# Expert phase of the mixture-of-experts layer: the bias selector ring shared by Pool and PE

A Trainium2 kernel in raw Bass, reviewed for correctness before it was run.

## The reference

~~~python
import numpy as np
import jax
import jax.numpy as jnp
def _softmax(x, axis=-1):
    return jax.nn.softmax(x, axis=axis)
def _gelu(x):
    return jax.nn.gelu(x, approximate=True)
def _silu(x):
    return jax.nn.silu(x)
def _sigmoid(x):
    return jax.nn.sigmoid(x)
def _layernorm(x, axis=-1, eps=1e-5):
    m = jnp.mean(x, axis=axis, keepdims=True)
    v = jnp.var(x, axis=axis, keepdims=True)
    return (x - m) / jnp.sqrt(v + eps)
def _scatter_add(tgt, idx, src, axis=0):
    return tgt.at[idx].add(src)
def _segment_sum(src, seg, n):
    return jax.ops.segment_sum(src, seg, n)
kernel_name = 'mk_conv_attn_hybrid_d2_conv_nchw256_356722'
def setup_inputs(seed: int = 0):
    np.random.seed(seed)
    _w = jnp.asarray
    def _rec_inputs():
        import jax
        import jax.numpy as jnp
        _gk = jax.random.key(seed)
        x = -0.0009438 + 1 * jax.random.normal(jax.random.fold_in(_gk, 1), (2, 256, 48, 48), jnp.float32)
        return x
    x = _rec_inputs()
    def _L0_conv_setup():
        import jax, jax.numpy as jnp
        import numpy as np
        def _ln(x, g, b, eps=1e-05):
            m = jnp.mean(x, -1, keepdims=True)
            xc = x - m
            v = jnp.mean(xc * xc, -1, keepdims=True)
            return xc * jax.lax.rsqrt(v + eps) * g + b
        def _ss2d(x, in_W, conv_W, conv_b, x_proj_W, dt_W, dt_b, A_logs, Ds, og, ob, out_W):
            B, H, Wd, _ = x.shape
            Di = in_W.shape[1]
            K = x_proj_W.shape[0]
            R = dt_W.shape[2]
            N = (x_proj_W.shape[1] - R) // 2
            x = x @ in_W
            x = x.transpose(0, 3, 1, 2)
            x = jax.lax.conv_general_dilated(x, conv_W, (1, 1), 'SAME', feature_group_count=Di, dimension_numbers=('NCHW', 'OIHW', 'NCHW'))
            x = jax.nn.silu(x + conv_b[None, :, None, None])
            L = H * Wd
            x0 = x.reshape(B, Di, L)
            x1 = x.transpose(0, 1, 3, 2).reshape(B, Di, L)
            xs = jnp.stack([x0, x1, x0[..., ::-1], x1[..., ::-1]], 1)
            dbl = jnp.einsum('bkdl,kcd->bkcl', xs, x_proj_W)
            dts, Bmat, Cmat = jnp.split(dbl, [R, R + N], axis=2)
            delta = jax.nn.softplus(jnp.einsum('bkrl,kdr->bkdl', dts, dt_W) + dt_b[None, :, :, None])
            A = -jnp.exp(A_logs).reshape(K, Di, N)
            d_t = delta.transpose(3, 0, 1, 2)
            u_t = xs.transpose(3, 0, 1, 2)
            B_t = Bmat.transpose(3, 0, 1, 2)
            C_t = Cmat.transpose(3, 0, 1, 2)
            def step(h, inp):
                d, u, Bv, Cv = inp
                dA = jnp.exp(d[..., None] * A)
                h = h * dA + (d * u)[..., None] * Bv[:, :, None, :]
                return (h, jnp.einsum('bkdn,bkn->bkd', h, Cv))
            h0 = jnp.zeros((B, K, Di, N), x.dtype)
            _, ys = jax.lax.scan(step, h0, (d_t, u_t, B_t, C_t))
            ys = ys.transpose(1, 2, 3, 0)
            ys = ys + xs * Ds.reshape(1, K, Di, 1)
            y = ys[:, 0] + ys[:, 2, :, ::-1]
            y2 = ys[:, 1] + ys[:, 3, :, ::-1]
            y = y + y2.reshape(B, Di, Wd, H).transpose(0, 1, 3, 2).reshape(B, Di, L)
            y = y.reshape(B, Di, H, Wd).transpose(0, 2, 3, 1)
            y = _ln(y, og, ob)
            return y @ out_W
        def _pvm(x, ln_g, ln_b, skip_scale, proj_W, proj_b, in_W, conv_W, conv_b, x_proj_W, dt_W, dt_b, A_logs, Ds, onorm_g, onorm_b, out_W):
            x = x.transpose(0, 2, 3, 1)
            xn = _ln(x, ln_g, ln_b)
            branches = jnp.split(xn, 4, axis=3)
            outs = [_ss2d(xi, in_W, conv_W, conv_b, x_proj_W, dt_W, dt_b, A_logs, Ds, onorm_g, onorm_b, out_W) + skip_scale * xi for xi in branches]
            y = jnp.concatenate(outs, -1)
            y = _ln(y, ln_g, ln_b)
            y = y @ proj_W + proj_b
            return y.transpose(0, 3, 1, 2)
        key = jax.random.key(seed)
        ks = jax.random.split(key, 16)
        B, C, H, W = (2, 256, 48, 48)
        Dm, Di, R, N, K, Co = (C // 4, C // 2, 4, 16, 4, 256)
        dt = jax.random.uniform(ks[10], (K, Di), minval=0.001, maxval=0.1)
        return {'x': jax.random.normal(ks[0], (B, C, H, W), jnp.float32), 'ln_g': jnp.ones((C,), jnp.float32), 'ln_b': jnp.zeros((C,), jnp.float32), 'skip_scale': jnp.ones((1,), jnp.float32), 'proj_W': jax.random.normal(ks[1], (C, Co), jnp.float32) * C ** (-0.5), 'proj_b': jnp.zeros((Co,), jnp.float32), 'in_W': jax.random.normal(ks[2], (Dm, Di), jnp.float32) * Dm ** (-0.5), 'conv_W': jax.random.normal(ks[3], (Di, 1, 3, 3), jnp.float32) * 0.2, 'conv_b': jax.random.normal(ks[4], (Di,), jnp.float32) * 0.02, 'x_proj_W': jax.random.normal(ks[5], (K, R + 2 * N, Di), jnp.float32) * Di ** (-0.5), 'dt_W': jax.random.normal(ks[6], (K, Di, R), jnp.float32) * R ** (-0.5), 'dt_b': dt + jnp.log(-jnp.expm1(-dt)), 'A_logs': jnp.log(jnp.tile(jnp.arange(1, N + 1, dtype=jnp.float32), (K * Di, 1))), 'Ds': jnp.ones((K * Di,), jnp.float32), 'onorm_g': jnp.ones((Di,), jnp.float32), 'onorm_b': jnp.zeros((Di,), jnp.float32), 'out_W': jax.random.normal(ks[7], (Di, Dm), jnp.float32) * Di ** (-0.5)}
    _L0_conv_all = _L0_conv_setup()
    _L0_conv_in = {k: v for k, v in _L0_conv_all.items() if k in ('ln_g', 'ln_b', 'skip_scale', 'proj_W', 'proj_b', 'in_W', 'conv_W', 'conv_b', 'x_proj_W', 'dt_W', 'dt_b', 'A_logs', 'Ds', 'onorm_g', 'onorm_b', 'out_W', )}
    del _L0_conv_all
    def _L1_attn_setup():
        import jax, jax.numpy as jnp
        import numpy as np
        TEMPERATURE = 1.0
        W_BLEND = 0.8
        EPS = 1e-12
        def _l2norm(x):
            n = jnp.sqrt(jnp.sum(x * x, axis=-1, keepdims=True))
            return x / jnp.maximum(n, EPS)
        key = jax.random.key(seed)
        feats = jax.random.normal(key, (4, 2048, 256), dtype=jnp.float32)
        return {'feats': feats}
    _L1_attn_all = _L1_attn_setup()
    _L1_attn_in = {k: v for k, v in _L1_attn_all.items() if k in ()}
    del _L1_attn_all
    def _L1_ffn_setup():
        import jax, jax.numpy as jnp
        import numpy as np
        B, T, D, H, E = (16, 4096, 256, 512, 8)
        key = jax.random.key(seed)
        ks = jax.random.split(key, 5)
        x = jax.random.normal(ks[0], (B, T, D), dtype=jnp.float32)
        gate_w = jax.random.normal(ks[1], (D, E), dtype=jnp.float32) * 0.02
        gate_b = jnp.zeros((E,), dtype=jnp.float32)
        W1 = jax.random.normal(ks[2], (E, D, H), dtype=jnp.float32) * 0.02
        b1 = jnp.zeros((E, H), dtype=jnp.float32)
        W2 = jax.random.normal(ks[3], (E, H, D), dtype=jnp.float32) * 0.02
        b2 = jnp.zeros((E, D), dtype=jnp.float32)
        return {'x': x, 'gate_w': gate_w, 'gate_b': gate_b, 'W1': W1, 'b1': b1, 'W2': W2, 'b2': b2}
    _L1_ffn_all = _L1_ffn_setup()
    _L1_ffn_in = {k: v for k, v in _L1_ffn_all.items() if k in ('gate_w', 'gate_b', 'W1', 'b1', 'W2', 'b2', )}
    del _L1_ffn_all
    return {
        "x": x,
        "L0_conv_ln_g": _L0_conv_in["ln_g"],
        "L0_conv_ln_b": _L0_conv_in["ln_b"],
        "L0_conv_skip_scale": _L0_conv_in["skip_scale"],
        "L0_conv_proj_W": _L0_conv_in["proj_W"],
        "L0_conv_proj_b": _L0_conv_in["proj_b"],
        "L0_conv_in_W": _L0_conv_in["in_W"],
        "L0_conv_conv_W": _L0_conv_in["conv_W"],
        "L0_conv_conv_b": _L0_conv_in["conv_b"],
        "L0_conv_x_proj_W": _L0_conv_in["x_proj_W"],
        "L0_conv_dt_W": _L0_conv_in["dt_W"],
        "L0_conv_dt_b": _L0_conv_in["dt_b"],
        "L0_conv_A_logs": _L0_conv_in["A_logs"],
        "L0_conv_Ds": _L0_conv_in["Ds"],
        "L0_conv_onorm_g": _L0_conv_in["onorm_g"],
        "L0_conv_onorm_b": _L0_conv_in["onorm_b"],
        "L0_conv_out_W": _L0_conv_in["out_W"],
        "L1_ffn_gate_w": _L1_ffn_in["gate_w"],
        "L1_ffn_gate_b": _L1_ffn_in["gate_b"],
        "L1_ffn_W1": _L1_ffn_in["W1"],
        "L1_ffn_b1": _L1_ffn_in["b1"],
        "L1_ffn_W2": _L1_ffn_in["W2"],
        "L1_ffn_b2": _L1_ffn_in["b2"],
    }
def reference(x, L0_conv_ln_g, L0_conv_ln_b, L0_conv_skip_scale, L0_conv_proj_W, L0_conv_proj_b, L0_conv_in_W, L0_conv_conv_W, L0_conv_conv_b, L0_conv_x_proj_W, L0_conv_dt_W, L0_conv_dt_b, L0_conv_A_logs, L0_conv_Ds, L0_conv_onorm_g, L0_conv_onorm_b, L0_conv_out_W, L1_ffn_gate_w, L1_ffn_gate_b, L1_ffn_W1, L1_ffn_b1, L1_ffn_W2, L1_ffn_b2):
    import jax
    import jax.numpy as jnp
    def _L0_conv_ref(x, ln_g, ln_b, skip_scale, proj_W, proj_b, in_W, conv_W, conv_b, x_proj_W, dt_W, dt_b, A_logs, Ds, onorm_g, onorm_b, out_W):
        import jax, jax.numpy as jnp
        import numpy as np
        def _ln(x, g, b, eps=1e-05):
            m = jnp.mean(x, -1, keepdims=True)
            xc = x - m
            v = jnp.mean(xc * xc, -1, keepdims=True)
            return xc * jax.lax.rsqrt(v + eps) * g + b
        def _ss2d(x, in_W, conv_W, conv_b, x_proj_W, dt_W, dt_b, A_logs, Ds, og, ob, out_W):
            B, H, Wd, _ = x.shape
            Di = in_W.shape[1]
            K = x_proj_W.shape[0]
            R = dt_W.shape[2]
            N = (x_proj_W.shape[1] - R) // 2
            x = x @ in_W
            x = x.transpose(0, 3, 1, 2)
            x = jax.lax.conv_general_dilated(x, conv_W, (1, 1), 'SAME', feature_group_count=Di, dimension_numbers=('NCHW', 'OIHW', 'NCHW'))
            x = jax.nn.silu(x + conv_b[None, :, None, None])
            L = H * Wd
            x0 = x.reshape(B, Di, L)
            x1 = x.transpose(0, 1, 3, 2).reshape(B, Di, L)
            xs = jnp.stack([x0, x1, x0[..., ::-1], x1[..., ::-1]], 1)
            dbl = jnp.einsum('bkdl,kcd->bkcl', xs, x_proj_W)
            dts, Bmat, Cmat = jnp.split(dbl, [R, R + N], axis=2)
            delta = jax.nn.softplus(jnp.einsum('bkrl,kdr->bkdl', dts, dt_W) + dt_b[None, :, :, None])
            A = -jnp.exp(A_logs).reshape(K, Di, N)
            d_t = delta.transpose(3, 0, 1, 2)
            u_t = xs.transpose(3, 0, 1, 2)
            B_t = Bmat.transpose(3, 0, 1, 2)
            C_t = Cmat.transpose(3, 0, 1, 2)
            def step(h, inp):
                d, u, Bv, Cv = inp
                dA = jnp.exp(d[..., None] * A)
                h = h * dA + (d * u)[..., None] * Bv[:, :, None, :]
                return (h, jnp.einsum('bkdn,bkn->bkd', h, Cv))
            h0 = jnp.zeros((B, K, Di, N), x.dtype)
            _, ys = jax.lax.scan(step, h0, (d_t, u_t, B_t, C_t))
            ys = ys.transpose(1, 2, 3, 0)
            ys = ys + xs * Ds.reshape(1, K, Di, 1)
            y = ys[:, 0] + ys[:, 2, :, ::-1]
            y2 = ys[:, 1] + ys[:, 3, :, ::-1]
            y = y + y2.reshape(B, Di, Wd, H).transpose(0, 1, 3, 2).reshape(B, Di, L)
            y = y.reshape(B, Di, H, Wd).transpose(0, 2, 3, 1)
            y = _ln(y, og, ob)
            return y @ out_W
        def _pvm(x, ln_g, ln_b, skip_scale, proj_W, proj_b, in_W, conv_W, conv_b, x_proj_W, dt_W, dt_b, A_logs, Ds, onorm_g, onorm_b, out_W):
            x = x.transpose(0, 2, 3, 1)
            xn = _ln(x, ln_g, ln_b)
            branches = jnp.split(xn, 4, axis=3)
            outs = [_ss2d(xi, in_W, conv_W, conv_b, x_proj_W, dt_W, dt_b, A_logs, Ds, onorm_g, onorm_b, out_W) + skip_scale * xi for xi in branches]
            y = jnp.concatenate(outs, -1)
            y = _ln(y, ln_g, ln_b)
            y = y @ proj_W + proj_b
            return y.transpose(0, 3, 1, 2)
        return _pvm(x, ln_g, ln_b, skip_scale, proj_W, proj_b, in_W, conv_W, conv_b, x_proj_W, dt_W, dt_b, A_logs, Ds, onorm_g, onorm_b, out_W)
    def _L1_attn_ref(feats):
        import jax, jax.numpy as jnp
        import numpy as np
        TEMPERATURE = 1.0
        W_BLEND = 0.8
        EPS = 1e-12
        def _l2norm(x):
            n = jnp.sqrt(jnp.sum(x * x, axis=-1, keepdims=True))
            return x / jnp.maximum(n, EPS)
        B, N, C = feats.shape
        f = _l2norm(feats.reshape(B * N, C))
        scores = jnp.matmul(f, f.T) / TEMPERATURE
        attn = jax.nn.softmax(scores, axis=-1)
        feats_att = jnp.matmul(attn, f)
        feats_fcm = f * W_BLEND + feats_att * (1.0 - W_BLEND)
        return _l2norm(feats_fcm.reshape(B, N, C))
    def _L1_ffn_ref(x, gate_w, gate_b, W1, b1, W2, b2):
        import jax, jax.numpy as jnp
        import numpy as np
        B, T, D, H, E = (16, 4096, 256, 512, 8)
        Bb, Tt, Dd = x.shape
        Ee = gate_w.shape[1]
        xf = x.reshape(-1, Dd)
        N = xf.shape[0]
        logits = xf @ gate_w + gate_b
        probs = jax.nn.softmax(logits, axis=-1)
        top2_vals, top2_idx = jax.lax.top_k(probs, 2)
        cw = jnp.zeros((N, Ee), dtype=xf.dtype).at[jnp.arange(N)[:, None], top2_idx].add(top2_vals)
        def step(acc, params):
            w1, bb1, w2, bb2, we = params
            h = jax.nn.gelu(xf @ w1 + bb1, approximate=False)
            y = h @ w2 + bb2
            return (acc + we[:, None] * y, None)
        out, _ = jax.lax.scan(step, jnp.zeros_like(xf), (W1, b1, W2, b2, cw.T))
        return out.reshape(Bb, Tt, Dd)
    def _gn(v, G=32, eps=1e-5):
        B_, C_, H_, W_ = v.shape
        g = v.reshape(B_, G, C_ // G, H_, W_)
        m = jnp.mean(g, axis=(2, 3, 4), keepdims=True)
        s = jnp.var(g, axis=(2, 3, 4), keepdims=True)
        return ((g - m) / jnp.sqrt(s + eps)).reshape(v.shape)
    def _ln_c(v, eps=1e-6):
        m = jnp.mean(v, axis=1, keepdims=True)
        s = jnp.var(v, axis=1, keepdims=True)
        return (v - m) / jnp.sqrt(s + eps)
    def _ln_t(v, eps=1e-5):
        m = jnp.mean(v, axis=-1, keepdims=True)
        s = jnp.var(v, axis=-1, keepdims=True)
        return (v - m) / jnp.sqrt(s + eps)
    def _to_tokens(v):
        B_, C_, H_, W_ = v.shape
        return v.reshape(B_, C_, H_ * W_).transpose(0, 2, 1)
    def _from_tokens(t, like):
        B_, C_, H_, W_ = like.shape
        return t.transpose(0, 2, 1).reshape(B_, C_, H_, W_)
    x = _L0_conv_ref(x, L0_conv_ln_g, L0_conv_ln_b, L0_conv_skip_scale, L0_conv_proj_W, L0_conv_proj_b, L0_conv_in_W, L0_conv_conv_W, L0_conv_conv_b, L0_conv_x_proj_W, L0_conv_dt_W, L0_conv_dt_b, L0_conv_A_logs, L0_conv_Ds, L0_conv_onorm_g, L0_conv_onorm_b, L0_conv_out_W)
    t = _to_tokens(x)
    t = t + _L1_attn_ref(_ln_t(t))
    t = t + _L1_ffn_ref(_ln_t(t), L1_ffn_gate_w, L1_ffn_gate_b, L1_ffn_W1, L1_ffn_b1, L1_ffn_W2, L1_ffn_b2)
    x = _from_tokens(t, x)
    return x
_drawn_inputs = setup_inputs
def setup_inputs(seed=0):
    import zlib
    import numpy as np
    out = dict(_drawn_inputs(seed))
    spreads = {'L0_conv_ln_g': (1.0, 0.2),
     'L0_conv_ln_b': (0.0, 0.1),
     'L0_conv_proj_b': (0.0, 0.1),
     'L0_conv_Ds': (1.0, 0.6),
     'L0_conv_onorm_g': (1.0, 0.2),
     'L0_conv_onorm_b': (0.0, 0.1),
     'L1_ffn_gate_b': (0.0, 0.666),
     'L1_ffn_b1': (0.0, 0.8),
     'L1_ffn_b2': (0.0, 0.364)}
    factors = {'L0_conv_x_proj_W': 4.426,
     'L0_conv_dt_W': 8.0,
     'L0_conv_dt_b': 8.0,
     'L0_conv_A_logs': 6.862,
     'L1_ffn_W1': 3.347,
     'L1_ffn_W2': 3.122}
    for name, (base, spread) in spreads.items():
        noise = np.random.default_rng([zlib.crc32(name.encode()), seed]).standard_normal(out[name].shape)
        drawn = base * np.exp(spread * noise) if base else spread * noise
        out[name] = jnp.asarray(drawn.astype(out[name].dtype))
    for name, factor in factors.items():
        out[name] = (out[name] * factor).astype(out[name].dtype)
    return out
~~~

## The kernel before

This version failed with a data race:

~~~text
RaceCondition: Single-core race (core 0)
READ(moe_sel0) without proper synchronization with prior op WRITE(moe_sel0) which is Pool instruction #2504, but this READ is only synchronized with Pool instructions through #2502.
Prior Instruction I-25788 :  PL TensorCopy wait:S[moe_up_done]>=1 out=[dt.float32r@moe_sel0_set:[[128, 40], [1, 128]]] in=[dt.float32@keep_sel_set+2:[[79, 40], [0, 128]]]  update:S[moe_sel_done]++1
Current Instruction I-26718 :  PE Matmult out=[dt.float32@moe_ps_y0_set:[[512, 128], [1, 256]]] in=[dt.float32r@keep_rows_set+512:[[768, 40], [1, 256]], dt.float32r@moe_sel0_set:[[128, 40], [1, 128]]] start_tensor_calc=True stop_tensor_calc=False tile_size=(64, 128) tile_position=(0, 0) 
~~~

Parts that the change does not touch are left out, as marked.

~~~python
import math
from contextlib import ExitStack
import concourse.bass as bass
from concourse import mybir
F32 = mybir.dt.float32
BF16 = mybir.dt.bfloat16
F32R = mybir.dt.float32r
U32 = mybir.dt.uint32
I32 = mybir.dt.int32
ALU = mybir.AluOpType
ACT = mybir.ActivationFunctionType
AX = mybir.AxisListType
B, C, H, W = 2, 256, 48, 48
L = H * W
NT = B * L
BR = 4
U = B * BR
DM = C // BR
D = 128
K = 4
R, N = 4, 16
WC = 768
NCH = L // WC
HW_ = WC // 2
STEPS = K * NCH
PAIRS = 2
SOFT = (4, 12)
WARM = (1, 3, 6, 8, 10, 13, 15)
HARD = tuple(n for n in range(N) if n not in SOFT + WARM)
NB = WC // 128
FLIP, HEAT = 10, 2
TT = 384
NTT = NT // TT
TPI = L // TT
KB = NT // 128
E, HF = 8, 512
HB = HF // 128
TILES = 2 * NT // 128 + E - 1
FAR = 8192
BROWS = 40
ROUND = 8388608.0
class Space:
    def __init__(self, nc, ctx, tag):
        self.nc, self.ctx, self.tag = nc, ctx, tag
    def sb(self, name, shape, dt=F32):
        return self.ctx.enter_context(self.nc.sbuf_tensor(f"{self.tag}_{name}", shape, dt))
    def ps(self, name, shape, dt=F32):
        return self.ctx.enter_context(self.nc.psum_tensor(f"{self.tag}_{name}", shape, dt))
    def sem(self, name):
        return self.nc.alloc_semaphore(f"{self.tag}_{name}")
# ... lines 51 to 147 left out
def norm_phase(nc, tag, src, dst, keep):
    LN = 6
    with ExitStack() as ctx:
# ... lines 151 to 161 left out
        STEP = 8
# ... lines 163 to 194 left out
        def _(dve):
            with dve.Fori(0, NTT // LN) as i:
                for ln in range(LN):
                    dve.wait_ge(link[ln], i * STEP + 2)
                    mean = ps_m[:, ln, 0:TT].unsqueeze(1).to_broadcast([128, 2, TT])
                    dve.tensor_tensor(xc[:, ln, :, :], x[:, ln, :, :], mean, ALU.subtract).then_inc(link[ln], 1)
                for ln in range(LN):
                    dve.wait_ge(link[ln], i * STEP + 7)
                    inv = rs[:, ln, :].unsqueeze(1).to_broadcast([128, 2, TT])
                    dve.tensor_tensor(xc[:, ln, :, :], xc[:, ln, :, :], inv, ALU.mult).then_inc(link[ln], 1)
        @block.scalar
# ... lines 206 to 227 left out
def delta_phase(nc, P, keep):
    with ExitStack() as ctx:
# ... lines 230 to 232 left out
        xt = [s.sb(f"xt{i}", [128, L]) for i in range(2)]
        ring = lambda name: [s.sb(f"{name}{i}", [128, WC]) for i in range(3)]
        mag, pos, lg, dm = ring("mag"), ring("pos"), ring("lg"), ring("dm")
        dd = [s.sb(f"dd{i}", [128, 2, WC]) for i in range(3)]
        bc = [s.sb(f"bc{i}", [4 * N, L]) for i in range(2)]
# ... lines 238 to 252 left out
        UP = U // 2
        Q = STEPS
# ... lines 255 to 298 left out
        def _(pe):
            def convolve(unit, k, t):
# ... lines 301 to 303 left out
                for dy in range(3):
                    rows = slice(r0 + dy, r0 + dy + TT // W)
                    pe.matmul(o, keep["w_pair"][:, dy, :], pad[:, k, rows, 0:W], start=dy == 0, stop=False)
                    mm = pe.matmul(o, keep["w_one"][:, dy, :], pad[0:64, k, rows, 2:W + 2], start=False, stop=dy == 2)
                mm.then_inc(c_full, 1)
            def pair(i, last):
# ... lines 310 to 452 left out
def scan_phase(nc, P, keep):
    with ExitStack() as ctx:
        s = Space(nc, ctx, "scan")
        ring = lambda name, n, shape=(128, WC), dt=F32: [s.sb(f"{name}{i}", list(shape), dt) for i in range(n)]
        CR, SR, PR, HR, DR, WR = 6, 2, 3, 6, 4, 2
        dd = ring("dd", 2, (128, 2, WC))
        cut = ring("cut", 2, dt=F32R)
        c_rep, b_rep = ring("c_rep", CR), ring("b_rep", SR)
        da, bu = ring("da", DR), ring("bu", SR)
        rows = ring("rows", 2, (N, WC))
        du_t = ring("du_t", 2, (128, WC + NB * N))
        warm = ring("warm", WR, (128, NB, 128))
        h, hc, y = ring("h", N), ring("hc", HR), ring("y", 2)
        ps_p = [s.ps(f"ps_p{i}", [128, 1024]) for i in range(PR)]
        ps_y = s.ps("ps_y", [128, 1024])
# ... lines 468 to 474 left out
        STEP = STEPS
        TILES = STEP * N
        NH, NS, NW = STEP * len(HARD), STEP * len(SOFT), STEP * len(WARM)
# ... lines 478 to 487 left out
        AHEAD, BEHIND, EARLY = 3, 8, 5
        block = ctx.enter_context(nc.Block())
        @block.sync
        def _(sp):
            def load_step(u, st, tile0):
# ... lines 493 to 496 left out
                sp.dma_start(cut[st % 2][0:2 * N, :].bitcast(F32), P["cut"][u, k, :, :, cn * WC:cn * WC + WC].rearrange("a n l -> (a n) l")).then_inc(dd_here[st % 2], 16)
                sp.dma_start(rows[st % 2][:, :], P["bc"][u, k, 0, :, cn * WC:cn * WC + WC]).then_inc(dd_here[st % 2], 16)
            def store(u, st):
                k, cn, _, _ = steps[st]
# ... lines 501 to 508 left out
            def unit(u, first, last):
                for t in range(TILES):
# ... lines 511 to 513 left out
                    if first and st == 0 and n == 0:
                        for q in range(2):
                            kk, cc, _, _ = steps[q]
                            sp.dma_start(dd[q][:, :, :], P["dd"][u, kk, cc]).then_inc(dd_here[q], 16)
                            sp.dma_start(cut[q][0:2 * N, :].bitcast(F32), P["cut"][u, kk, :, :, cc * WC:cc * WC + WC].rearrange("a n l -> (a n) l")).then_inc(dd_here[q], 16)
                            sp.dma_start(rows[q][:, :], P["bc"][u, kk, 0, :, cc * WC:cc * WC + WC]).then_inc(dd_here[q], 16)
                    if n == 8 and not (first and st == 0):
                        nxt = st + 1
# ... lines 522 to 556 left out
        def _(pe):
# ... lines 558 to 565 left out
            def flip(u, st, at, first, last):
# ... lines 567 to 571 left out
                for b in range(NB):
                    mm = pe.transpose(o[:, WC + b * N:WC + b * N + N], rows[st % 2][:, b * 128:b * 128 + 128], keep["ident"][0:N, 0:N])
                mm.then_inc(flip_full, 1)
            def spread(u, t, first, last):
# ... lines 576 to 770 left out
def merge_phase(nc, P, keep):
    LN = 6
    LAST = 13
    with ExitStack() as ctx:
# ... lines 775 to 787 left out
        TL = TPI // LN
        PU = TL * LAST
# ... lines 790 to 887 left out
def project_phase(nc, P, keep, f_hi, f_lo):
    LN = 3
    LAST = 17
    with ExitStack() as ctx:
# ... lines 892 to 902 left out
        at = lambda x, i, ln: x[:, :, bass.ds(i * (LN * TT) + ln * TT, TT)]
        both = lambda x: x.unsqueeze(1).to_broadcast([128, 2, TT])
        @block.sync
        def _(sp):
# ... lines 907 to 1063 left out
def blend_phase(nc, P, keep, f_hi, f_lo, o_t, den):
    LN = 3
    LAST = 19
    with ExitStack() as ctx:
# ... lines 1068 to 1080 left out
        at = lambda x, i, ln: x[:, :, bass.ds(i * (LN * TT) + ln * TT, TT)]
        both = lambda x: x.unsqueeze(1).to_broadcast([128, 2, TT])
        BL = TT // 128
        @block.sync
# ... lines 1085 to 1097 left out
        def _(dve):
# ... lines 1099 to 1106 left out
            with dve.Fori(0, NTT // LN) as i:
                for ln in range(LN):
                    dve.wait_ge(link[ln], i * LAST + 1)
                    w = den_w[:, bass.ds(i * (LN * BL) + ln * BL, BL)].unsqueeze(2).to_broadcast([128, BL, 128])
                    eye = keep["ident"][:, :].unsqueeze(1).to_broadcast([128, BL, 128])
                    dve.tensor_tensor(dg[:, ln, :, :], eye, w, ALU.mult).then_inc(link[ln], 1)
                for ln in range(LN):
# ... lines 1114 to 1180 left out
def gate_phase(nc, P, w, keep, xl, we):
    with ExitStack() as ctx:
        s = Space(nc, ctx, "gate")
        raw = [s.sb(f"raw{i}", [128, 2 * HF]) for i in range(2)]
        rows = s.sb("rows", [BROWS, HF + C])
        gw = s.sb("gw", [128, 2, E])
        gb = s.sb("gb", [128, E])
# ... lines 1188 to 1223 left out
        for e in range(E):
            srcs.append((w["W1"][e].rearrange("(h p) n -> p h n", h=2), 2, we["w1_hi"][:, e * 2 * HF:(e + 1) * 2 * HF], we["w1_lo"][:, e * 2 * HF:(e + 1) * 2 * HF]))
            srcs.append((w["W2"][e].rearrange("(h p) n -> p h n", h=HB), HB, we["w2_hi"][:, e * HB * C:(e + 1) * HB * C], we["w2_lo"][:, e * HB * C:(e + 1) * HB * C]))
        PAIRS_T = KB // 2
        JC = 2 * KB
        block = ctx.enter_context(nc.Block())
        wide = lambda x: x.to_broadcast([128, KB, E])
        @block.sync
        def _(sp):
            sp.dma_start(gw[:, :, :], w["gate_w"].rearrange("(h p) e -> p h e", h=2)).then_inc(loaded, 16)
            sp.dma_start(gb[:, :], w["gate_b"].partition_broadcast(128)).then_inc(loaded, 16)
            sp.wait_ge(zeroed, 1)
            sp.dma_start(P["xt"][0:1, :], rows[E:E + 1, 0:C]).then_inc(zero_out, 16)
            for at in (0, 32):
                sp.dma_start(rows[at:at + E, 0:HF], w["b1"]).then_inc(rows_here, 16)
                sp.dma_start(rows[at:at + E, HF:HF + C], w["b2"]).then_inc(rows_here, 16)
            def weights(n):
                src, parts, _, _ = srcs[n]
# ... lines 1242 to 1253 left out
        def _(pool):
            pool.memset(rows[:, :], 0.0).then_inc(zeroed, 1)
            pool.memset(tri[:, :], 1.0).then_inc(const_done, 1)
            pool.memset(mask[:, :, :, :], 1.0).then_inc(const_done, 1)
# ... lines 1258 to 1295 left out
        @block.scalar
        def _(act):
            def cut(n):
                _, parts, hi, _ = srcs[n]
                act.wait_ge(raw_here[n % 2], 16 * (n // 2 + 1))
                act.activation(hi, raw[n % 2][:, :], ACT.Copy).then_inc(hi_cut, 1)
            def move(n):
                act.wait_ge(turned, n + 1)
                if n >= 2:
                    act.wait_ge(stored[n % 2], 16 * (n // 2))
                act.activation(xt[n % 2][:, :, :].rearrange("p a c -> p (a c)"), ps_t[n % 2][:, :], ACT.Copy).then_inc(moved, 1)
            act.wait_ge(rows_here, 64)
            act.activation(we["rows"][:, :], rows[:, :], ACT.Copy).then_inc(rows_cut, 1)
            for n in range(2 * E):
                cut(n)
            act.wait_ge(step_done, 3)
            act.activation(dif[:, :, :], dif[:, :, :], ACT.Exp).then_inc(ex_done, 1)
            act.activation(ex2[:, :, :], dif2[:, :, :], ACT.Exp).then_inc(ex_done, 1)
            for n in range(PAIRS_T):
                move(n)
        @block.vector
        def _(dve):
            dve.wait_ge(rows_cut, 1)
            dve.tensor_tensor(we["rows"][32:32 + E, :], rows[32:32 + E, :], we["rows"][32:32 + E, :].bitcast(F32), ALU.subtract)
            dve.wait_ge(count_full, 1)
            dve.tensor_copy(row[:, :], ps_r[:, 0, 0:1]).then_inc(one_done, 1)
            dve.wait_ge(gate_full, 1)
            logits = ps_g[:, 0:KB * E].rearrange("p (j e) -> p j e", e=E)
            dve.tensor_tensor(lg[:, :, :], logits, gb[:, :].unsqueeze(1).to_broadcast([128, KB, E]), ALU.add).then_inc(step_done, 1)
            dve.wait_ge(step_done, 1)
            for j in range(KB):
                last = dve.max(top[:, j, :], lg[:, j, :])
            last.then_inc(step_done, 1)
            dve.wait_ge(step_done, 2)
            dve.tensor_tensor(dif[:, :, :], lg[:, :, :], wide(top[:, :, 0:1]), ALU.subtract)
            dve.tensor_tensor(dif2[:, :, :], top[:, :, 0:2], top[:, :, 0:1].to_broadcast([128, KB, 2]), ALU.subtract).then_inc(step_done, 1)
            for j in range(KB):
                last = dve.max_index(idx[:, j, :], top[:, j, :], lg[:, j, :])
            last.then_inc(step_done, 1)
            dve.wait_ge(step_done, 4)
            dve.tensor_copy(pick[:, :, :], idx[:, :, 0:2]).then_inc(step_done, 1)
            dve.wait_ge(step_done, 5)
            dve.wait_ge(const_done, 5)
            eight = iota[:, 0:E].unsqueeze(1).to_broadcast([128, KB, E])
            for c in range(2):
                dve.tensor_tensor(one[:, c, :, :], eight, wide(pick[:, :, c:c + 1]), ALU.is_equal).then_inc(one_done, 1)
            dve.wait_ge(one_done, 3)
            c_at = lambda n: iota[:, 0:n]
            dve.tensor_scalar(part[:, :], row[:, :], 32.0, 32.0, ALU.is_ge, ALU.mult).then_inc(step_done, 1)
            for c in range(2):
                at = iota[:, 0:KB]
                dve.tensor_scalar(ident[:, c, :], at, 128.0, float(1 + FAR * c), ALU.mult, ALU.add)
            dve.tensor_scalar(spare[:, :], iota[:, 0:TILES], 128.0, float(2 * FAR), ALU.mult, ALU.add).then_inc(step_done, 1)
            dve.wait_ge(step_done, 7)
            dve.tensor_tensor(part[:, :], row[:, :], part[:, :], ALU.subtract).then_inc(step_done, 1)
            dve.tensor_scalar(ident[:, :, :], ident[:, :, :], row[:, 0:1], None, ALU.add)
            dve.tensor_scalar(spare[:, :], spare[:, :], row[:, 0:1], None, ALU.add)
            dve.wait_ge(count_full, 2)
            for c in range(2):
                last = dve.tensor_copy(tot[:, :, c, :], ps_c[:, c, 0:KB * E].rearrange("p (j e) -> p e j", e=E))
            last.then_inc(rank_done, 1)
            dve.wait_ge(rank_done, 1)
            flat = lambda x: x[:, :, :, :].rearrange("p e c j -> p (e c j)")
            dve.tensor_tensor_scan(flat(run), flat(mask), flat(tot), 0.0, ALU.mult, ALU.add).then_inc(rank_done, 1)
            dve.wait_ge(rank_done, 2)
            dve.tensor_scalar(num[:, :], run[:, :, 1, KB - 1], 1.0 / 128, 127.0 / 128 - 127.0 / 256, ALU.mult, ALU.add).then_inc(rank_done, 1)
            dve.tensor_tensor(tot[:, :, :, :], run[:, :, :, :], tot[:, :, :, :], ALU.subtract)
            dve.wait_ge(rank_done, 3)
            dve.tensor_scalar(num[:, :], num[:, :], ROUND, -ROUND, ALU.add, ALU.add).then_inc(rank_done, 1)
            dve.wait_ge(rank_done, 4)
            dve.tensor_tensor_scan(cum[:, :], keep["ones"][:, 0:E], num[:, :], 0.0, ALU.mult, ALU.add).then_inc(rank_done, 1)
            dve.wait_ge(rank_done, 5)
            dve.tensor_tensor(base[:, :], cum[:, :], num[:, :], ALU.subtract).then_inc(rank_done, 1)
            dve.tensor_tensor(past[:, :, :], iota[:, 0:TILES].unsqueeze(2).to_broadcast([128, TILES, E]),
                              cum[:, :].unsqueeze(1).to_broadcast([128, TILES, E]), ALU.is_ge)
            dve.wait_ge(rank_done, 6)
            dve.tensor_scalar(base[:, :], base[:, :], 128.0, None, ALU.mult).then_inc(rank_done, 1)
            dve.wait_ge(rank_done, 7)
            dve.tensor_tensor(tot[:, :, :, :].rearrange("p e c j -> p e (c j)"), tot[:, :, :, :].rearrange("p e c j -> p e (c j)"),
                              base[:, :].unsqueeze(2).to_broadcast([128, E, JC]), ALU.add).then_inc(rank_done, 1)
            dve.tensor_reduce(own[:, :], past[:, :, :], AX.X, ALU.add)
            dve.wait_ge(rank_done, 8)
            for c in range(2):
                v = tot[:, :, c, :].rearrange("p e j -> p j e")
                last = dve.tensor_tensor(v, v, ps_r[:, c, 0:KB * E].rearrange("p (j e) -> p j e", e=E), ALU.add)
            last.then_inc(rank_done, 1)
            dve.wait_ge(rank_done, 9)
            for c in range(2):
                v = tot[:, :, c, :].rearrange("p e j -> p j e")
                last = dve.tensor_tensor(one[:, c, :, :], one[:, c, :, :], v, ALU.mult)
            last.then_inc(rank_done, 1)
            dve.wait_ge(rank_done, 10)
            dve.tensor_reduce(slot[:, :], one[:, :, :, :].rearrange("p c j e -> p (c j) e"), AX.X, ALU.add).then_inc(rank_done, 1)
            dve.wait_ge(rank_done, 11)
            dve.tensor_scalar(qt[:, :], slot[:, :], 1.0 / 128, -127.0 / 256, ALU.mult, ALU.add).then_inc(rank_done, 1)
            dve.wait_ge(rank_done, 12)
            dve.tensor_scalar(qt[:, :], qt[:, :], ROUND, -ROUND, ALU.add, ALU.add).then_inc(rank_done, 1)
            dve.wait_ge(rank_done, 13)
            dve.scalar_tensor_tensor(rt[:, :], qt[:, :], -128.0, slot[:, :], ALU.mult, ALU.add).then_inc(rank_done, 1)
            dve.wait_ge(rank_done, 14)
            name = ident[:, :, :].rearrange("p c j -> p (c j)")
            for n in range(JC):
                if n >= 2:
                    dve.wait_ge(listed, n - 1)
                dve.tensor_scalar(hot_r[n % 2][:, :], iota[:, :], rt[:, n:n + 1], None, ALU.is_equal).then_inc(hot_done, 1)
                dve.tensor_scalar(hot_q[n % 2][:, :], iota[:, 0:TILES], qt[:, n:n + 1], name[:, n:n + 1], ALU.is_equal, ALU.mult).then_inc(hot_done, 1)
            dve.tensor_scalar(own[:, :], own[:, :], float(E - 1), None, ALU.min).then_inc(out_done, 1)
            dve.wait_ge(out_done, 1)
            dve.tensor_copy(we["own"][:, :], own[0:1, :])
            dve.tensor_scalar(we["sel"][:, :], own[0:BROWS, :], part[0:BROWS, 0:1], None, ALU.is_equal)
            dve.wait_ge(ex_done, 2)
            dve.tensor_reduce(sm[:, :, :], dif[:, :, :], AX.X, ALU.add).then_inc(out_done, 1)
            dve.wait_ge(out_done, 2)
            dve.reciprocal(inv[:, :, :], sm[:, :, :]).then_inc(out_done, 1)
            dve.wait_ge(out_done, 3)
            dve.tensor_tensor(we["v"][:, :, :], ex2[:, :, :], inv[:, :, :].to_broadcast([128, KB, 2]), ALU.mult)
            dve.wait_ge(listed, JC)
            dve.tensor_copy(ids[:, :], ps_i[:, 0:TILES]).then_inc(out_done, 1)
            dve.wait_ge(out_done, 4)
            dve.tensor_scalar(far[:, :], ids[:, :], float(FAR), -float(FAR), ALU.is_ge, ALU.mult).then_inc(out_done, 1)
            dve.wait_ge(out_done, 5)
            dve.tensor_tensor(far[:, :], far[:, :], ids[:, :], ALU.add).then_inc(out_done, 1)
            dve.scalar_tensor_tensor(spare[:, :], ids[:, :], 0.0, spare[:, :], ALU.is_equal, ALU.mult).then_inc(out_done, 1)
            dve.wait_ge(out_done, 7)
            dve.tensor_tensor(ids[:, :], ids[:, :], spare[:, :], ALU.add).then_inc(out_done, 1)
            dve.tensor_copy(we["from"][:, :], far[:, :])
            dve.wait_ge(out_done, 8)
            dve.tensor_copy(we["to"][:, :], ids[:, :])
def expert_phase(nc, P, keep, acc, we, out):
    with ExitStack() as ctx:
        s = Space(nc, ctx, "moe")
        ring = lambda name, n, shape, dt=F32: [s.sb(f"{name}{i}", shape, dt) for i in range(n)]
        XR, YR = 3, 3
        xg, yo = ring("xg", XR, [128, C]), ring("yo", YR, [128, C])
        x_hi, x_lo = ring("x_hi", 2, [128, 2, 128], F32R), ring("x_lo", 2, [128, 2, 128], F32R)
        sel = ring("sel", 2, [BROWS, 128], F32R)
        g = ring("g", 2, [128, HF])
        h_hi, h_lo = ring("h_hi", 2, [128, HB, 128], F32R), ring("h_lo", 2, [128, HB, 128], F32R)
        yb = ring("yb", 2, [128, 2, TT // 128, C])
        ps_x, ps_h, ps_t, ps_y = ([s.ps(f"{n}{i}", [128, 512]) for i in range(2)] for n in ("ps_x", "ps_h", "ps_t", "ps_y"))
        came = [s.sem(f"came{i}") for i in range(XR)]
        sent = [s.sem(f"sent{i}") for i in range(YR)]
        x_turned, xh_done, xl_done, up_done, g_done, h_turned, hh_done, hl_done, down_done, y_moved, sel_done = (
            s.sem(n) for n in ("x_turned", "xh_done", "xl_done", "up_done", "g_done", "h_turned", "hh_done", "hl_done", "down_done", "y_moved", "sel_done"))
        acc_here, out_gone = s.sem("acc_here"), s.sem("out_gone")
        y_here = [s.sem("y_here0"), s.sem("y_here1")]
        first_done, both_done, back_done, out_done = (s.sem(n) for n in ("first_done", "both_done", "back_done", "out_done"))
        BL = TT // 128
        block = ctx.enter_context(nc.Block())
        ov = out.rearrange("b (h p) y x -> b p h (y x)", h=2)
        @block.gpsimd
        def _(pool):
            def gather(i):
                if i >= XR:
                    pool.wait_ge(x_turned, i - XR + 1)
                pool.indirect_dma_start(xg[i % XR][:, :], None, P["xt"], bass.IndirectOffsetOnAxis(we["from"][:, i:i + 1], 0)).then_inc(came[i % XR], 16)
            def choose(i):
                if i >= 2:
                    pool.wait_ge(up_done, i - 1)
                pool.tensor_copy(sel[i % 2][:, :], we["sel"][:, i:i + 1].to_broadcast([BROWS, 128])).then_inc(sel_done, 1)
            def scatter(i):
                pool.wait_ge(y_moved, i + 1)
                pool.indirect_dma_start(P["y2"], bass.IndirectOffsetOnAxis(we["to"][:, i:i + 1], 0), yo[i % YR][:, :], None).then_inc(sent[i % YR], 16)
            for i in range(2):
                gather(i)
            choose(0)
            for i in range(TILES):
                if i + 2 < TILES:
                    gather(i + 2)
                if i + 1 < TILES:
                    choose(i + 1)
                if i >= 2:
                    scatter(i - 2)
            scatter(TILES - 2)
            scatter(TILES - 1)
        @block.sync
        def _(sp):
            for t in range(NTT):
                sp.dma_start(acc[:, :, t * TT:t * TT + TT], P["x2"][t]).then_inc(acc_here, 16)
            for k in range(YR):
                sp.wait_ge(sent[k], 16 * ((TILES + YR - 1 - k) // YR))
            def load(t):
                if t >= 2:
                    sp.wait_ge(both_done, BL * (t - 1))
                for c in range(2):
                    at = 1 + FAR * c + t * TT
                    sp.dma_start(yb[t % 2][:, c, :, :], P["y2"][at:at + TT, :].rearrange("(a p) n -> p a n", p=128)).then_inc(y_here[t % 2], 16)
            load(0)
            for t in range(NTT):
                if t + 1 < NTT:
                    load(t + 1)
                sp.wait_ge(out_done, t + 1)
                b, n = divmod(t, TPI)
                sp.dma_start(ov[b, :, :, n * TT:n * TT + TT], acc[:, :, t * TT:t * TT + TT]).then_inc(out_gone, 16)
            sp.wait_ge(out_gone, 16 * NTT)
        @block.tensor
        def _(pe):
            def turn_x(i):
                pe.wait_ge(came[i % XR], 16 * (i // XR + 1))
                if i >= 2:
                    pe.wait_ge(xl_done, i - 1)
                for h in range(2):
                    mm = pe.transpose(ps_x[i % 2][:, h * 128:h * 128 + 128], xg[i % XR][:, h * 128:h * 128 + 128], keep["ident"][:, :])
                mm.then_inc(x_turned, 1)
            def up(i, e):
                pe.wait_ge(sel_done, i + 1)
                if i >= 2:
                    pe.wait_ge(g_done, i - 1)
                o = ps_h[i % 2][:, :]
                pe.matmul(o, sel[i % 2][:, :], we["rows"][:, 0:HF], start=True, stop=False)
                pe.wait_ge(xl_done, i + 1)
                for h in range(2):
                    w_hi = we["w1_hi"][:, bass.ds(e * (2 * HF) + h * HF, HF)]
                    w_lo = we["w1_lo"][:, bass.ds(e * (2 * HF) + h * HF, HF)]
                    pe.matmul(o, x_hi[i % 2][:, h, :], w_lo, start=False, stop=False)
                    pe.matmul(o, x_lo[i % 2][:, h, :], w_hi, start=False, stop=False)
                    mm = pe.matmul(o, x_hi[i % 2][:, h, :], w_hi, start=False, stop=h == 1)
                mm.then_inc(up_done, 1)
            def turn_h(i):
                pe.wait_ge(g_done, i + 1)
                if i >= 2:
                    pe.wait_ge(hl_done, i - 1)
                for b in range(HB):
                    mm = pe.transpose(ps_t[i % 2][:, b * 128:b * 128 + 128], g[i % 2][:, b * 128:b * 128 + 128], keep["ident"][:, :])
                mm.then_inc(h_turned, 1)
            def down(i, e):
                if i >= 2:
                    pe.wait_ge(y_moved, i - 1)
                o = ps_y[i % 2][:, 0:C]
                pe.matmul(o, sel[i % 2][:, :], we["rows"][:, HF:HF + C], start=True, stop=False)
                pe.wait_ge(hl_done, i + 1)
                for b in range(HB):
                    w_hi = we["w2_hi"][:, bass.ds(e * (HB * C) + b * C, C)]
                    w_lo = we["w2_lo"][:, bass.ds(e * (HB * C) + b * C, C)]
                    pe.matmul(o, h_hi[i % 2][:, b, :], w_lo, start=False, stop=False)
                    pe.matmul(o, h_lo[i % 2][:, b, :], w_hi, start=False, stop=False)
                    mm = pe.matmul(o, h_hi[i % 2][:, b, :], w_hi, start=False, stop=b == HB - 1)
                mm.then_inc(down_done, 1)
            turn_x(0)
            before = None
            for i in range(TILES):
                e = pe.value_load(we["own"][0:1, i:i + 1], min_val=0, max_val=E - 1)
                up(i, e)
                if i + 1 < TILES:
                    turn_x(i + 1)
                if i:
                    down(i - 1, before)
                turn_h(i)
                before = e
            down(TILES - 1, before)
            for t in range(NTT):
                pe.wait_ge(both_done, BL * t + BL)
                if t >= 2:
                    pe.wait_ge(out_done, t - 1)
                for h in range(2):
                    o = (ps_x if h == 0 else ps_h)[t % 2]
                    for a in range(BL):
                        mm = pe.transpose(o[:, a * 128:a * 128 + 128], yb[t % 2][:, 0, a, h * 128:h * 128 + 128], keep["ident"][:, :])
                mm.then_inc(back_done, 1)
        @block.scalar
        def _(act):
            def cut_x(i):
                act.wait_ge(x_turned, i + 1)
                if i >= 2:
                    act.wait_ge(up_done, i - 1)
                act.activation(x_hi[i % 2][:, :, :].rearrange("p a b -> p (a b)"), ps_x[i % 2][:, 0:C], ACT.Copy).then_inc(xh_done, 1)
            cut_x(0)
            for i in range(TILES):
                act.wait_ge(up_done, i + 1)
                if i >= 2:
                    act.wait_ge(h_turned, i - 1)
                act.activation(g[i % 2][:, :], ps_h[i % 2][:, :], ACT.Gelu).then_inc(g_done, 1)
                if i + 1 < TILES:
                    cut_x(i + 1)
                act.wait_ge(h_turned, i + 1)
                if i >= 2:
                    act.wait_ge(down_done, i - 1)
                act.activation(h_hi[i % 2][:, :, :].rearrange("p a b -> p (a b)"), ps_t[i % 2][:, :], ACT.Copy).then_inc(hh_done, 1)
            for t in range(NTT):
                act.wait_ge(y_here[t % 2], 32 * (t // 2 + 1))
                for a in range(BL):
                    v = yb[t % 2][:, 0, a, :]
                    act.activation(v, v, ACT.Identity, scale=we["v"][:, t * BL + a, 0:1]).then_inc(first_done, 1)
        @block.vector
        def _(dve):
            def cut_x(i):
                dve.wait_ge(xh_done, i + 1)
                v = lambda x: x[:, :, :].rearrange("p a b -> p (a b)")
                dve.tensor_tensor(v(x_lo[i % 2]), ps_x[i % 2][:, 0:C], v(x_hi[i % 2]).bitcast(F32), ALU.subtract).then_inc(xl_done, 1)
            def move_y(i):
                dve.wait_ge(down_done, i + 1)
                if i >= YR:
                    dve.wait_ge(sent[i % YR], 16 * (i // YR))
                dve.tensor_copy(yo[i % YR][:, :], ps_y[i % 2][:, 0:C]).then_inc(y_moved, 1)
            cut_x(0)
            for i in range(TILES):
                if i + 1 < TILES:
                    cut_x(i + 1)
                if i:
                    move_y(i - 1)
                dve.wait_ge(hh_done, i + 1)
                v = lambda x: x[:, :, :].rearrange("p a b -> p (a b)")
                dve.tensor_tensor(v(h_lo[i % 2]), ps_t[i % 2][:, :], v(h_hi[i % 2]).bitcast(F32), ALU.subtract).then_inc(hl_done, 1)
            move_y(TILES - 1)
            def join(t):
                for a in range(BL):
                    dve.wait_ge(first_done, BL * t + a + 1)
                    v = yb[t % 2][:, 0, a, :]
                    dve.scalar_tensor_tensor(v, yb[t % 2][:, 1, a, :], we["v"][:, t * BL + a, 1:2], v, ALU.mult, ALU.add).then_inc(both_done, 1)
            def add(t):
                dve.wait_ge(acc_here, 16 * NTT)
                dve.wait_ge(back_done, t + 1)
                for h in range(2):
                    v = acc[:, h, t * TT:t * TT + TT]
                    last = dve.tensor_tensor(v, v, (ps_x if h == 0 else ps_h)[t % 2][:, 0:TT], ALU.add)
                last.then_inc(out_done, 1)
            join(0)
            for t in range(NTT):
                if t + 1 < NTT:
                    join(t + 1)
                add(t)
def conv_attn_hybrid_kernel(nc, x, w0, w1, out):
    dram = lambda name, shape, dt=F32: nc.dram_tensor(name, shape, dt).ap()
    P = {
        "xn": dram("xn_dram", (B, C, L)),
        "xs": dram("xs_dram", (U, 128, L)),
        "dd": dram("dd_dram", (U, K, NCH, 128, 2, WC)),
        "bc": dram("bc_dram", (U, K, 2, N, L)),
        "cut": dram("cut_dram", (U, K, 2, N, L)),
        "y": dram("y_dram", (U, K, NCH, 128, WC)),
        "z": dram("z_dram", (B, C, L)),
        "zn": dram("zn_dram", (B, C, L)),
        "x1": dram("x1_dram", (NTT, 128, 2, TT)),
        "x2": dram("x2_dram", (NTT, 128, 2, TT)),
        "xt": dram("xt_dram", (1 + NT, C)),
        "y2": dram("y2_dram", (2 * FAR + 1 + TILES * 128, C)),
    }
    with ExitStack() as ctx:
        s = Space(nc, ctx, "keep")
        shapes = {
            "ident": [128, 128], "ones_c": [128, 128], "ones": [128, 128], "eps": [128, 1], "ln_2_20": [128, 1],
            "ln_g": [128, 2], "ln_b": [128, 2], "proj_b": [128, 2], "proj_W": [128, 2, C],
        }
        scan_shapes = {
            "ones_d": [128, 128], "a_neg": [D, K, N],
            "w_eff": [128, K, D], "w_bc": [128, PAIRS, 4 * N], "w_pair": [128, 3, D], "w_one": [DM, 3, D],
            "dt_b": [D, K], "conv_b": [D, 1], "onorm_g": [D, 1], "onorm_b": [D, 1], "out_W": [D, DM], "d_sum": [D, 1],
            "skip": [DM, 1],
        }
        keep = {name: s.sb(name, shape) for name, shape in shapes.items()}
        with nc.cleanup_on_exit(), ExitStack() as mamba:
            m = Space(nc, mamba, "layer0")
            keep |= {name: m.sb(name, shape) for name, shape in scan_shapes.items()}
            keep["b_sel"] = m.sb("b_sel", [128, N, 128], F32R)
            setup_phase(nc, P, w0, keep)
            norm_phase(nc, "norm0", x.rearrange("b c y x -> b c (y x)"), P["xn"], keep)
            delta_phase(nc, P, keep)
            scan_phase(nc, P, keep)
            merge_phase(nc, P, keep)
        norm_phase(nc, "norm1", P["z"], P["zn"], keep)
        o_t = s.sb("o_t", [128, 2, NT])
        with ExitStack() as attn:
            f_hi, f_lo = (attn.enter_context(nc.sbuf_tensor(n, [128, 2, NT], F32R)) for n in ("f_hi", "f_lo"))
            den = attn.enter_context(nc.sbuf_tensor("den", [128, KB, NTT], F32))
            project_phase(nc, P, keep, f_hi, f_lo)
            attention_phase(nc, keep, f_hi, f_lo, o_t, den)
            blend_phase(nc, P, keep, f_hi, f_lo, o_t, den)
        we = {n: s.sb(n, [128, E * 2 * HF], F32R) for n in ("w1_hi", "w1_lo")}
        we |= {n: s.sb(n, [128, E * HB * C], F32R) for n in ("w2_hi", "w2_lo")}
        we["rows"], we["sel"] = s.sb("rows", [BROWS, HF + C], F32R), s.sb("sel", [BROWS, TILES])
        we["v"], we["own"] = s.sb("v", [128, KB, 2]), s.sb("own", [1, TILES], I32)
        we["from"], we["to"] = s.sb("from", [128, TILES], I32), s.sb("to", [128, TILES], I32)
        gate_phase(nc, P, w1, keep, o_t, we)
        expert_phase(nc, P, keep, o_t, we, out)
_L0 = ["ln_g", "ln_b", "skip_scale", "proj_W", "proj_b", "in_W", "conv_W", "conv_b", "x_proj_W", "dt_W", "dt_b",
       "A_logs", "Ds", "onorm_g", "onorm_b", "out_W"]
_L1 = ["gate_w", "gate_b", "W1", "b1", "W2", "b2"]
def kernel(**inputs):
# ... lines 1674 to 1678 left out
    for name, value in inputs.items():
        a = _np.ascontiguousarray(value)
        arrays[f"in_{name}"] = a
        args[name] = nc.dram_tensor(f"in_{name}", a.shape, mybir.dt.from_np(a.dtype), kind="ExternalInput").ap()
    out = nc.dram_tensor("out_x", (B, C, H, W), F32, kind="ExternalOutput").ap()
# ... lines 1684 to 1687 left out
~~~

## The change

Each expert tile picks its bias rows with a selector `sel`, which Pool writes and PE reads in both the up and the down projection. The selector ring grows from two buffers to three. Pool now reuses a buffer only after the down projection that last read it has finished, so Pool can still prepare selectors ahead of PE while both reads of a buffer are covered.

~~~diff
--- before.py
+++ after.py
@@ -1427,9 +1427,9 @@
         ring = lambda name, n, shape, dt=F32: [s.sb(f"{name}{i}", shape, dt) for i in range(n)]
         XR, YR = 3, 3
         xg, yo = ring("xg", XR, [128, C]), ring("yo", YR, [128, C])
         x_hi, x_lo = ring("x_hi", 2, [128, 2, 128], F32R), ring("x_lo", 2, [128, 2, 128], F32R)
-        sel = ring("sel", 2, [BROWS, 128], F32R)
+        sel = ring("sel", 3, [BROWS, 128], F32R)
         g = ring("g", 2, [128, HF])
         h_hi, h_lo = ring("h_hi", 2, [128, HB, 128], F32R), ring("h_lo", 2, [128, HB, 128], F32R)
         yb = ring("yb", 2, [128, 2, TT // 128, C])
         ps_x, ps_h, ps_t, ps_y = ([s.ps(f"{n}{i}", [128, 512]) for i in range(2)] for n in ("ps_x", "ps_h", "ps_t", "ps_y"))
@@ -1449,11 +1449,11 @@
                 if i >= XR:
                     pool.wait_ge(x_turned, i - XR + 1)
                 pool.indirect_dma_start(xg[i % XR][:, :], None, P["xt"], bass.IndirectOffsetOnAxis(we["from"][:, i:i + 1], 0)).then_inc(came[i % XR], 16)
             def choose(i):
-                if i >= 2:
-                    pool.wait_ge(up_done, i - 1)
-                pool.tensor_copy(sel[i % 2][:, :], we["sel"][:, i:i + 1].to_broadcast([BROWS, 128])).then_inc(sel_done, 1)
+                if i >= 3:
+                    pool.wait_ge(down_done, i - 2)
+                pool.tensor_copy(sel[i % 3][:, :], we["sel"][:, i:i + 1].to_broadcast([BROWS, 128])).then_inc(sel_done, 1)
             def scatter(i):
                 pool.wait_ge(y_moved, i + 1)
                 pool.indirect_dma_start(P["y2"], bass.IndirectOffsetOnAxis(we["to"][:, i:i + 1], 0), yo[i % YR][:, :], None).then_inc(sent[i % YR], 16)
             for i in range(2):
@@ -1501,9 +1501,9 @@
                 pe.wait_ge(sel_done, i + 1)
                 if i >= 2:
                     pe.wait_ge(g_done, i - 1)
                 o = ps_h[i % 2][:, :]
-                pe.matmul(o, sel[i % 2][:, :], we["rows"][:, 0:HF], start=True, stop=False)
+                pe.matmul(o, sel[i % 3][:, :], we["rows"][:, 0:HF], start=True, stop=False)
                 pe.wait_ge(xl_done, i + 1)
                 for h in range(2):
                     w_hi = we["w1_hi"][:, bass.ds(e * (2 * HF) + h * HF, HF)]
                     w_lo = we["w1_lo"][:, bass.ds(e * (2 * HF) + h * HF, HF)]
@@ -1521,9 +1521,9 @@
             def down(i, e):
                 if i >= 2:
                     pe.wait_ge(y_moved, i - 1)
                 o = ps_y[i % 2][:, 0:C]
-                pe.matmul(o, sel[i % 2][:, :], we["rows"][:, HF:HF + C], start=True, stop=False)
+                pe.matmul(o, sel[i % 3][:, :], we["rows"][:, HF:HF + C], start=True, stop=False)
                 pe.wait_ge(hl_done, i + 1)
                 for b in range(HB):
                     w_hi = we["w2_hi"][:, bass.ds(e * (HB * C) + b * C, C)]
                     w_lo = we["w2_lo"][:, bass.ds(e * (HB * C) + b * C, C)]
~~~

## The check

The check is the build for the chip, then a run in the instruction-level simulator with its race detector on. The run must end, and the outputs must be finite and agree with the reference within bounds. The ways it can end:

A. it passes
B. a data race: two accesses to the same memory (SBUF, PSUM or DRAM) that nothing orders, a PSUM bank conflict among them
C. a semaphore race: a wait that different increments can meet, or an increment or clear that is not ordered with a wait and can change what the wait sees
D. deadlock or hang: instructions wait on each other for ever, whether the build finds the cycle, the simulator stops, or the run times out
E. NaN or inf turns up in an output or on the way
F. wrong values: finite, but they differ from the reference by more than the check allows
G. a read of memory that was never written or still holds another tile's data, or an access out of bounds
H. the build refuses the kernel: no space, an operand or instruction that the hardware rules do not allow, or a check of the builder such as low-precision accumulation
I. the chip stops the program with an error

## The review, before the run

**The changed ring.** `choose(i)` writes `sel[i % 3]`, last read by `up(i-3)` and `down(i-3)`. `pool.wait_ge(down_done, i - 2)` means that `down(0..i-3)` are complete. PE runs `up(i-3)` before `down(i-3)`, so both reads are covered. In the other direction, `up(i)` waits `sel_done >= i + 1`. `down(i)` comes later on the same engine, and `choose(i+3)` cannot start before it. All three index sites use `% 3`. The reported race is closed.

**Deadlock.** `choose(i)` sits in Pool trip i-1 and needs `down(i-3)`, which is in PE trip i-2. That trip needs `choose(i-2)` and `gather(i-1)`, both earlier on Pool. `gather(i+1)` needs `turn_x(i-2)`, and `scatter(i-4)` needs `move_y(i-4)`. All of these point backward, so there is no cycle.

**Space.** One more selector costs 512 B per partition.
- Kept tensors and expert weights take about 176.2 KB (decimal), of which `o_t` is 36,864 B and the four weight tensors 131,072 B.
- The expert rings take 36,352 B, for a total near 212.6 KB.
- The Trainium skill's SBUF page gives about 208 KiB usable, which is 212,992 B. It fits, but narrowly.

**Other expert buffers, found safe.**
- `xg`: `x_turned` guards reuse, with one gather in flight per `came` semaphore.
- `x_hi`/`x_lo`: `up_done >= i-1`, then `xh_done`, then `xl_done`.
- `g`, `h_hi`, `h_lo`: `h_turned`, `down_done` and `hh_done` order reuse.
- `yo`: `sent[i % YR] >= 16 * (i // YR)`. The final waits equal the number of scatters per slot over 79 tiles.
- PSUM: eight full-bank tensors. ACT reads before DVE through `xh_done`/`hh_done`, and PE returns only after `xl_done`, `g_done`, `hl_done`, `y_moved` or, for the back transposes from `t = 2`, `out_done`.
- `yb`: sync passes `out_done` before the reload, which covers the back transposes.

**Scatter into `y2`.** Up to three indirect writes are in flight. Their rows are distinct: token rows, or spare rows at `2*FAR + 128*tile + p`. Only a detector that charges each indirect write with the whole tensor would object.

**Routing numerics: the least trusted place.** The earlier run stopped at the first reuse of `sel`, so the routing results had not yet reached an output. `qt` should be floor(slot/128). It is computed as `slot/128 - 127/256`, then `tensor_scalar(qt, qt, ROUND, -ROUND, ALU.add, ALU.add)` with `ROUND = 8388608.0` = 2^23.

That constant is sure to round to an integer only for arguments at or above zero, because just below 2^23 the fp32 spacing is 0.5. Slots start at 0, because `base` of the first expert is 0.
- Slot 0 gives -0.49609. The sum 8388607.5039 rounds to 8388607.5, so `qt` = -0.5.
- Slot 31 gives -0.2539, which also yields -0.5.
- Slot 32 gives -0.2461, which yields 0.

So slots 0 to 31 get `qt` = -0.5. The count `num` uses the same trick safely, since its argument is at least 0.496.

For these slots `rt = slot - 128*qt` becomes 64 to 95. In `hot_q`, `iota == -0.5` never matches, so nothing is listed. Rows 0 to 31 of tile 0 then keep id 0: they gather the zero row and scatter to spare rows.

The corresponding rows `1 + FAR*c + token` of `y2` are never written; no clearing of `y2` is visible. `load(t)` nevertheless reads every token row for both choices. Unwritten DRAM is NaN in the simulator. The `ACT.Identity` scale or the `scalar_tensor_tensor` join keeps it NaN, and the back transpose and `add` carry it into `acc` and the output.

The change does not touch this. With the race gone, the run should get through the expert loop and reach it. A cleared `y2` would give finite wrong values instead.

Chances: A 6%, B 11%, C 2%, D 2%, E 60%, F 8%, G 6%, H 4%, I 1%.

Forecast: E

## The result

The version produced NaN or inf.

~~~text
NonfiniteError: y2_dram has 512 nan elements, 0.5208333333333333%
~~~

## The repair

A later version passed the same check. Against the failing version:

~~~diff
--- before.py
+++ after.py
@@ -32,19 +32,19 @@
 TT = 384
 NTT = NT // TT
 TPI = L // TT
 KB = NT // 128
 E, HF = 8, 512
 HB = HF // 128
 TILES = 2 * NT // 128 + E - 1
 FAR = 8192
 BROWS = 40
-ROUND = 8388608.0
+ROUND = 12582912.0
 class Space:
     def __init__(self, nc, ctx, tag):
         self.nc, self.ctx, self.tag = nc, ctx, tag
     def sb(self, name, shape, dt=F32):
         return self.ctx.enter_context(self.nc.sbuf_tensor(f"{self.tag}_{name}", shape, dt))
     def ps(self, name, shape, dt=F32):
         return self.ctx.enter_context(self.nc.psum_tensor(f"{self.tag}_{name}", shape, dt))
     def sem(self, name):
         return self.nc.alloc_semaphore(f"{self.tag}_{name}")
~~~

## Why

**The fault.** The cause lies outside the diff, in `ROUND = 8388608.0` and this line of the gate phase:

`dve.tensor_scalar(qt[:, :], qt[:, :], ROUND, -ROUND, ALU.add, ALU.add).then_inc(rank_done, 1)`

Adding and subtracting a large constant is meant to round to an integer. With 8388608 = 2^23 this is sure to give an integer for arguments from zero up to 2^23, but not for negative ones. From 2^23 to 2^24 the fp32 spacing is 1, but just below 2^23 it is 0.5.

**The arithmetic.** The line before forms `slot/128 - 127/256`, so that rounding gives floor(slot/128).
- Slot 0 gives -0.49609. The sum 8388607.50391 rounds to 8388607.5, so `qt` is -0.5.
- Slot 31 gives -0.25391. The sum 8388607.74609 also rounds to 8388607.5.
- Slot 32 gives -0.24609. The sum rounds to 8388608, and `qt` is 0.

Slots 0 to 31 belong to the first expert that has any assignment; its `base` is 0.

**From there to the message.** `hot_q` compares `iota` with -0.5 and matches nothing, so these assignments are never listed. Their places in tile 0 keep id 0. They gather the zero row and are scattered to spare rows. The rows `1 + FAR*c + token` of `y2` that these assignments own are never written.

In the expert phase, sync waits on `sent` for all 79 tiles before it loads any of `y2`. Then `load(t)` reads `P["y2"][at:at + TT, :]` for both choices. One such read has 384 × 256 = 98,304 elements, and 512 of 98,304 is exactly the printed 0.5208333333333333 %. So the check stopped at one load in which two whole rows of 256 were NaN.

Two rows in a load is compatible with at most 32 lost assignments. The gate bias spread of 0.666 outweighs a logit spread of about 0.02 × 16 = 0.32, so the first expert may be chosen rarely.

**The change under review.** It orders `sel` correctly. Since `load(0)` comes after the waits on every scatter, the run passed through the whole expert loop without the old race. It exposed the rounding fault and did not create it.

**The repair.** It changes one constant. 12582912 is 1.5 × 2^23, so small negative and positive arguments both leave the sum between 2^23 and 2^24, where the spacing is 1. Slot 0 now gives 12582911.50391, which rounds to 12582912, and `qt` is 0. The assignments in slots 0 to 31 are then listed, computed and scattered.

This is a cure, because the rows receive their true values; clearing `y2` would only have hidden the NaN. The other visible use of `ROUND`, on `num`, gives the same results with either constant. Its argument is at least 127/256 and is always an odd multiple of 1/256, so it never meets a tie.

**Not settled.** The message does not say which `t` and `c` the load had, nor which tokens were lost. How many assignments the first expert has is not shown.

## On a chip

It would do harm: up to 32 expert assignments would never be computed, and the final join would use whatever `y2` held in HBM before, giving wrong outputs with no error required. This rests on the kernel's code and on the Trainium skill's VectorE page, which gives fp32 internal compute. What unwritten HBM holds on a chip is shown nowhere here.

## The review in hindsight

The review was right in letter and cause. The deciding step was to evaluate the rounding trick at the smallest argument: "just below 2^23 the fp32 spacing is 0.5". It found the exact boundary between slots 31 and 32. It then followed -0.5 through `hot_q`, the id list and the scatter to unwritten rows of `y2`. It also separated the harmless use on `num` from the harmful one on `qt`.

One detail differs from the run. The review expected the NaN to travel through the join and the back transpose into `acc` and the output. The simulator stopped earlier, at a 384-row load from `y2_dram`. The worry about several indirect scatters in flight at once did not come true; `load(0)` is issued only after all of them, and no race was reported.

## What to carry to other kernels

When a kernel rounds by adding and subtracting a large constant, evaluate it at the smallest and largest arguments. 2^23 can leave a half when the argument is negative, while 1.5 × 2^23 also handles small negative ones. When a fix removes an early stop, review the code behind that stop as if it were new, including index arithmetic that the diff does not touch. For a buffer filled by an indirect scatter and read whole, check that every row read has a writer.
